# A change to a kernel

A Trainium2 kernel in raw Bass. Each change is traced through the code before it is run; then its result is given, and at the end why.

## The inputs

From the reference program:

~~~python
kernel_name = 'mk_flamingo_gated_d1_seqx_r8_8a0301'
~~~

The reference program's inputs, by name, type and shape:

~~~text
x: float32 [128, 64, 128]
ctx_1024: float32 [128, 64, 128]
g_xattn: float32 [1]
g_ffn: float32 [1]
L0_xattn_W_q: float32 [128, 128]
L0_xattn_b_q: float32 [128]
L0_xattn_W_k: float32 [128, 128]
L0_xattn_b_k: float32 [128]
L0_xattn_W_v: float32 [128, 128]
L0_xattn_b_v: float32 [128]
L0_xattn_W_o: float32 [128, 128]
L0_xattn_b_o: float32 [128]
L0_ffn_w_red: float32 [128, 16]
L0_ffn_wg: float32 [8, 16]
L0_ffn_W1: float32 [8, 128, 256]
L0_ffn_b1: float32 [8, 256]
L0_ffn_W2: float32 [8, 256, 128]
L0_ffn_b2: float32 [8, 128]
~~~

## The kernel

This version passes the check below. Parts that the changes do not touch are left out, as marked.

~~~python
from contextlib import ExitStack
import concourse.bass as bass
from concourse import mybir
ALU = mybir.AluOpType
ACT = mybir.ActivationFunctionType
F32 = mybir.dt.float32
BF16 = mybir.dt.bfloat16
U32 = mybir.dt.uint32
I32 = mybir.dt.int32
AX_X = mybir.AxisListType.X
P = 128
D = 128
H = 16
DK = D // H
S = 64
B = 128
N = B * S
CU = 4
CT = CU * P
NC = N // CT
NU = N // P
RT = 4
HI = H // RT
EPS = 1e-5
ISC = float(DK) ** -0.5
NE = 8
GD = 16
HID = 256
HH = HID // P
NT = (N + NE * (P - 1)) // P
RW = D + 4
R_RSTD, R_MEAN, R_GATE, R_ID = D, D + 1, D + 2, D + 3
ROWS = N + P
NB = 10
LAG1, LAG2, LAGV, LAGO = 4, 10, 11, 12
GROUPS = [(0, 16), (16, 32), (32, 48), (48, 64)]
T1 = (GROUPS[-1][0] * P - NE * (P - 1)) // P
T2 = NT - T1
SLOTS = NU + LAGO + 2
def x1_slot(c):
    return CU * c + CU - 1 + LAGO
def gate_slots(c):
    first = x1_slot(c) + 1
    if c == NC - 1:
        return first, first, first, first + 1, first + 1
    if c == NC - 2:
        return first, first + 1, first + 2, first + 3, first + 3
    return first, first + 1, first + 2, first + 3, first + 5
def route_slot(g):
    return gate_slots(GROUPS[g][1] // CU - 1)[4] + 1
def count_slot(g):
    r = route_slot(g)
    return r + 3 if r + 3 < CU * NC else r + 1
def gated_block(nc, x, ctx_in, g_xattn, g_ffn, W_q, b_q, W_k, b_k, W_v, b_v, W_o, b_o, w_red, wg, W1, b1, W2, b2, out):
    es = ExitStack()
    with es:
        def sb(name, shape, dt=F32):
            return es.enter_context(nc.sbuf_tensor(name, shape, dt))
        def pb(name, shape, dt=F32):
            return es.enter_context(nc.psum_tensor(name, shape, dt))
        def sem(name):
            return es.enter_context(nc.semaphore(name))
        x_t = x.rearrange("(t two) s d -> (two s) t d", two=2)
        c_t = ctx_in.rearrange("(t two) s d -> (two s) t d", two=2)
        out_rows = out.rearrange("b s d -> (b s) d")
        records = nc.dram_tensor("records", [NE * ROWS + P, RW], F32, kind="Internal").ap()
        b2_parts = nc.dram_tensor("b2_parts", [3, NE * D], BF16, kind="Internal").ap()
        ident = sb("ident", [P, P])
        wq, wk, wv, wo = (sb(n, [P, D]) for n in ("wq", "wk", "wv", "wo"))
        wqp, wkp = sb("wqp", [P, D]), sb("wkp", [P, D])
        brow, browp = sb("brow", [1, 2, D]), sb("browp", [1, 2, D])
        one = sb("one", [1, 1])
        b16 = sb("b16", [P, 2])
        bvc, bvb = sb("bvc", [P, 1]), sb("bvb", [P, D])
        bo, tgbo = sb("bo", [P, D]), sb("tgbo", [P, D])
        gx, tg, gf, tgf = (sb(n, [P, 1]) for n in ("gx", "tg", "gf", "tgf"))
        wo4 = sb("wo4", [P, 2, 2, D])
        swap = sb("swap", [P, P])
        bmask = sb("bmask", [P, 2])
        kz = sb("kz", [P, 48])
        usum = sb("usum", [P, 8])
        usel = sb("usel", [P, CU, S], BF16)
        imask = sb("imask", [P, HI], BF16)
        mhalf = sb("mhalf", [P, CU])
        wred, wredT = sb("wred", [P, GD]), sb("wredT", [GD, P])
        wgs, wgn, wg2 = (sb(n, [NE, GD]) for n in ("wgs", "wgn", "wg2"))
        wgT = sb("wgT", [GD, NE])
        nrm = sb("nrm", [NE, 4])
        wmean = sb("wmean", [GD, 2])
        wc = sb("wc", [P, NE])
        w1 = sb("w1", [P, NE, HID])
        w2 = sb("w2", [P, NE, HH, D])
        w1l = sb("w1l", [P, NE, HID])
        bw = sb("bw", [P, 8])
        bhl = sb("bhl", [P, 3, 8], BF16)
        br = sb("br", [P, 2, 8])
        b2s = sb("b2s", [P, NE, D], BF16)
        pick = sb("pick", [P, P], BF16)
        tri, ones = sb("tri", [P, P], BF16), sb("ones", [P, P], BF16)
        XR = sb("XR", [P, NU, RW])
        X = XR[:, :, 0:D]
        XC = [sb(f"XC{i}", [P, CU, D]) for i in range(2)]
        C = [sb(f"C{i}", [P, CU, D]) for i in range(2)]
        st, mv = sb("st", [P, CU, 6]), sb("mv", [P, CU, 2])
        ve, rstd = sb("ve", [P, CU]), sb("rstd", [P, CU])
        gst, gmv = sb("gst", [P, CU, 6]), sb("gmv", [P, CU, 2])
        gve, grstd = sb("gve", [P, CU]), sb("grstd", [P, CU])
        xn = sb("xn", [P, CU, D])
        xT, cT, xgT = sb("xT", [P, CT]), sb("cT", [P, CT]), sb("xgT", [P, CT])
        Qf = sb("Qf", [P, CT])
        qb = [sb(f"qb{i}", [P, CT], BF16) for i in range(2)]
        kb = sb("kb", [P, CT], BF16)
        kT = [sb(f"kT{i}", [P, CT]) for i in range(3)]
        Kd = [sb(f"Kd{i}", [P, HI, CT], BF16) for i in range(2)]
        Qd = [sb(f"Qd{i}", [P, HI, CT]) for i in range(3)]
        V = [sb(f"V{i}", [P, CU, H, 32]) for i in range(3)]
        mx = [sb(f"mx{i}", [P, RT, P // RT]) for i in range(2)]
        mS = [sb(f"mS{i}", [P, P], BF16) for i in range(2)]
        MD = [sb(f"MD{i}", [P, HI, P], BF16) for i in range(2)]
        PT = [sb(f"PT{i}", [P, H, S]) for i in range(2)]
        rec = sb("rec", [P, P])
        OT = [sb(f"OT{i}", [P, P]) for i in range(2)]
        rank, ebase = sb("rank", [P, NE]), sb("ebase", [P, NE])
        base = [sb(f"base{i}", [P, NE]) for i in range(len(GROUPS))]
        lg = sb("lg", [P, NU, NE])
        oh = sb("oh", [P, NU, NE], BF16)
        pos = sb("pos", [P, NU], U32)
        gn = max(b - a for a, b in GROUPS)
        ex, ey, ky = (sb(n, [P, gn, NE]) for n in ("ex", "ey", "ky"))
        col = sb("col", [P, 6, gn])
        cnt = sb("cnt", [P, gn + 1, NE])
        blank = sb("blank", [P, RW])
        eid, row = sb("eid", [P, NT], I32), sb("row", [P, NT], I32)
        tile_i, tile_no = sb("tile_i", [P, T1], I32), sb("tile_no", [P, T1])
        cmpt = sb("cmpt", [P, T1, NE])
        rowf, rsum = sb("rowf", [P, T1]), sb("rsum", [P, T1])
        tl = sb("tl", [P, 10, NE])
        ti = sb("ti", [P, 2, NE], I32)
        edge = sb("edge", [P, NE + 1])
        bpos = sb("bpos", [P, NE], I32)
        rr = [sb(f"rr{i}", [P, RW]) for i in range(NB)]
        fo = [sb(f"fo{i}", [P, D]) for i in range(NB)]
        fx = [sb(f"fx{i}", [P, D]) for i in range(2)]
        fxT = [sb(f"fxT{i}", [P, P]) for i in range(2)]
        fg = [sb(f"fg{i}", [P, HID]) for i in range(2)]
        fgT = [sb(f"fgT{i}", [P, HH, P]) for i in range(2)]
        sc = pb("sc", [P, RT, 512])
        pv = pb("pv", [P, 512])
        m0, m1, m2 = (pb(n, [P, 512]) for n in ("m0", "m1", "m2"))
        x_in = [sem(f"x_in{i}") for i in range(2)]
        c_in = [sem(f"c_in{i}") for i in range(2)]
        qk_in, w_in = sem("qk_in"), sem("w_in")
        we_in, bp_out, bs_in, w1_in, w1_ok = (sem(n) for n in ("we_in", "bp_out", "bs_in", "w1_in", "w1_ok"))
        ident_ok, const_ok, zero_v, zero_p = sem("ident_ok"), sem("const_ok"), sem("zero_v"), sem("zero_p")
        pstep = sem("pstep")
        kz_ok, perm_ok, brow_ok, bvb_ok, sel_ok = (sem(n) for n in ("kz_ok", "perm_ok", "brow_ok", "bvb_ok", "sel_ok"))
        bcol_ps, b16_ok, tg_ok, bvo_ps, tgbo_ok = (sem(n) for n in ("bcol_ps", "b16_ok", "tg_ok", "bvo_ps", "tgbo_ok"))
        nrm_ok, wgn_ok, wred_ps, wgn_ps, wgT_ok, wc_ps, wc_ok = (
            sem(n) for n in ("nrm_ok", "wgn_ok", "wred_ps", "wgn_ps", "wgT_ok", "wc_ps", "wc_ok"))
        bhl_ok = sem("bhl_ok")
        chain = sem("chain")
        st_ok, mv_ok, ve_ok, rstd_ok, xn_ok, xb_ok = (
            sem(n) for n in ("st_ok", "mv_ok", "ve_ok", "rstd_ok", "xn_ok", "xb_ok"))
        xT_ps, cT_ps, xT_sb, cT_sb = (sem(n) for n in ("xT_ps", "cT_ps", "xT_sb", "cT_sb"))
        q_ps, k_ps, v_ps = (sem(n) for n in ("q_ps", "k_ps", "v_ps"))
        qb_ok, qf_ok, kb_ok, kT_ok, v_ok = (sem(n) for n in ("qb_ok", "qf_ok", "kb_ok", "kT_ok", "v_ok"))
        kd_in = [sem(f"kd_in{i}") for i in range(2)]
        qd_in = [sem(f"qd_in{i}") for i in range(3)]
        md_ok = sem("md_ok")
        imask_ok, swap_ok, swap_ps, wo4_ok = (sem(n) for n in ("imask_ok", "swap_ok", "swap_ps", "wo4_ok"))
        s1_ps, mx_ok, mT_ps, mS_ok, s2_ps, pt_ok = (sem(n) for n in ("s1_ps", "mx_ok", "mT_ps", "mS_ok", "s2_ps", "pt_ok"))
        pv_ps, rec_ok, ot_ok, x1_ok = (sem(n) for n in ("pv_ps", "rec_ok", "ot_ok", "x1_ok"))
        gst_ok, gmv_ok, g_stat, g_rstd, g_pay, g_tr, g_xT, g_lg, g_lgv = (
            sem(n) for n in ("gst_ok", "gmv_ok", "g_stat", "g_rstd", "g_pay", "g_tr", "g_xT", "g_lg", "g_lgv"))
        diff_ok, ex_ok, oh_ok, cnt_ps, cnt_rd, pos_ok, gate_ok = (
            sem(n) for n in ("diff_ok", "ex_ok", "oh_ok", "cnt_ps", "cnt_rd", "pos_ok", "gate_ok"))
        rec_out, fill_out, blank_out = sem("rec_out"), sem("fill_out"), sem("blank_out")
        eid_ok, row_ok, bpos_ok = sem("eid_ok"), sem("row_ok"), sem("bpos_ok")
        r_in = [sem(f"r_in{i}") for i in range(NB)]
        scat = [sem(f"scat{i}") for i in range(NB)]
        f_xn, f_tr, f_xT, f_h, f_g, f_gtr, f_gT, f_o, f_out = (
            sem(n) for n in ("f_xn", "f_tr", "f_xT", "f_h", "f_g", "f_gtr", "f_gT", "f_o", "f_out"))
        NQK, NWI, NWE = 4, 8, 1 + NE
        def pv_turn(k):
            return k - LAGV + 1
        def block_of(t, b):
            return slice(32 * t, 32 * t + 32), slice(S * b, S * b + S)
        def tokens(n, b):
            u = n % CU
            return slice(P * u + S * b, P * u + S * b + S)
        gate_tr, gate_lg, gate_st, gate_mv = {}, {}, {}, {}
        for c in range(NC):
            a, m, t, l0, l1 = gate_slots(c)
            gate_st.setdefault(a, []).append(c)
            gate_mv.setdefault(m, []).append(c)
            gate_tr.setdefault(t, []).append(c)
            gate_lg.setdefault(l0, []).append((c, 0))
            gate_lg.setdefault(l1, []).append((c, 1))
        route_at = {route_slot(g): g for g in range(len(GROUPS))}
        count_at = {count_slot(g): g for g in range(len(GROUPS))}
        sends = {10: (3, 3), 11: (3, 3), 12: (2, 2), 14: (3, 3), 15: (4, 6), 17: (0, 9), 18: (0, 7)}
        def gate_banks(c):
            return {NC - 1: (m0, m1, m0), NC - 2: (m2, m2, m1)}.get(c, (m2, m2, m2))
        f_bank = (pv, m2)
        LAST = len(GROUPS) - 1
        PHASE2 = 3
        SEND0 = 5
        def first_of_four(i):
            return (i if i < T1 else i - T1) % 4 == 0
        def four(i):
            return range(i, min(i + 4, T1 if i < T1 else NT))
        block = es.enter_context(nc.Block())
        @block.sync
        def _(sp):
            def load_x(c):
                sp.dma_start(XC[c % 2][:, :, :], x_t[:, CU * c:CU * c + CU]).then_inc(x_in[c % 2], 16)
            def load_c(c):
                sp.dma_start(C[c % 2][:, :, :], c_t[:, CU * c:CU * c + CU]).then_inc(c_in[c % 2], 16)
            load_x(0)
            load_c(0)
            load_x(1)
            load_c(1)
            def weights(s):
                for e in range(2 * s - 2, 2 * s):
                    if 1 <= s < 5:
                        sp.dma_start(w1[:, e], W1[e]).then_inc(w1_in, 16)
                        sp.dma_start(w1l[:, e], W1[e, D - 1:D, :].to_broadcast([P, HID])).then_inc(w1_in, 16)
                for e in range(2 * s - 10, 2 * s - 8):
                    if 5 <= s < 9:
                        sp.dma_start(w2[:, e], W2.rearrange("e (m p) c -> e p m c", m=HH)[e]).then_inc(we_in, 16)
                if s == 5:
                    sp.wait_ge(bhl_ok, 1)
                    for r in range(3):
                        sp.dma_start(b2_parts[r].rearrange("(p b) -> p b", b=8), bhl[:, r, :]).then_inc(bp_out, 16)
                if s == 7:
                    sp.wait_ge(bp_out, 16 * 3)
                    sp.wait_ge(const_ok, 1)
                    sp.dma_start(b2s[0:3, :, :].rearrange("p e c -> p (e c)"), b2_parts).then_inc(bs_in, 16)
                if s == 9:
                    sp.wait_ge(w1_ok, 2)
                    sp.dma_start(w1[D - 1:D, :, :], b1.rearrange("(o e) h -> o e h", o=1)).then_inc(bs_in, 16)
            for s in range(NC):
                if s + 2 < NC:
                    sp.wait_ge(xn_ok, s + 1)
                    sp.wait_ge(xb_ok, s + 1)
                    load_x(s + 2)
                    sp.wait_ge(cT_ps, s + 1)
                    load_c(s + 2)
                sp.wait_ge(kb_ok, s + 1)
                if s < 2:
                    sp.wait_ge(zero_v, s + 1)
                else:
                    sp.wait_ge(s1_ps, CU * (s - 1))
                for i in range(HI):
                    sp.dma_start(Kd[s % 2][i::HI, i, :], kb[i::HI, :]).then_inc(kd_in[s % 2], 16)
                sp.wait_ge(qf_ok, s + 1)
                if s < 3:
                    sp.wait_ge(zero_v, s + 3)
                else:
                    sp.wait_ge(s2_ps, CU * (s - 2))
                for i in range(HI):
                    sp.dma_start(Qd[s % 3][i::HI, i, :], Qf[i::HI, :]).then_inc(qd_in[s % 3], 16)
                weights(s)
            row_of = {}
            def record(i):
                q = i % NB
                if i >= NB:
                    sp.wait_ge(scat[q], 16 * (i // NB))
                if first_of_four(i):
                    row_of.update(zip(four(i), nc.values_load_multi_w_load_instructions(
                        row[0:1, four(i).start:four(i).stop], (mybir.EngineType.SP,), min_val=0, max_val=NE * ROWS,
                        skip_runtime_bounds_check_because="a count of rows, cut at the blank block's first")[1]))
                sp.dma_start(rr[q][:, :], records[bass.ds(row_of.pop(i), P), :]).then_inc(r_in[q], 16)
            sp.wait_ge(row_ok, 1)
            sp.wait_ge(rec_out, 16 * GROUPS[LAST][0])
            for i in range(T1):
                record(i)
                e = (i - NB) // 2
                if i == NB:
                    sp.wait_ge(bpos_ok, 1)
                if (i - NB) % 2 == 0 and 0 <= e < NE:
                    r = sp.value_load(bpos[0:1, e:e + 1], min_val=0, max_val=NE * ROWS)
                    sp.dma_start(records[bass.ds(r, P), :], blank[:, :]).then_inc(blank_out, 16)
            sp.wait_ge(fill_out, 16)
            sp.wait_ge(blank_out, 16 * NE)
            sp.wait_ge(rec_out, 16 * NU)
            sp.wait_ge(row_ok, 2)
            for i in range(T1, NT):
                record(i)
            for q in range(NB):
                sp.wait_ge(scat[q], 16 * ((NT - 1 - q) // NB + 1))
        @block.gpsimd
        def _(pool):
            nc.gpsimd.memset(one[:, :], 1.0)
            nc.gpsimd.memset(mhalf[:, :], -0.5)
            nc.gpsimd.memset(ident[:, :], 0.0).then_inc(pstep, 1)
            pool.wait_ge(pstep, 1)
            nc.gpsimd.affine_select(out=ident[:, :], in_=ident[:, :], compare_op=ALU.not_equal, fill=1.0, base=0,
                                    pattern=[[-1, P]], channel_multiplier=1).then_inc(ident_ok, 1)
            def norm(c):
                pool.wait_ge(ve_ok, c + 1)
                nc.gpsimd.tensor_tensor(rstd[:, :], ve[:, :], mhalf[:, :], ALU.pow).then_inc(rstd_ok, 1)
                pool.wait_ge(rstd_ok, c + 1)
                if c >= 1:
                    pool.wait_ge(xT_ps, c)
                for u in range(CU):
                    i = nc.gpsimd.tensor_scalar(xn[:, u, :], XC[c % 2][:, u, :], mv[:, u, 0:1], rstd[:, u:u + 1],
                                                ALU.subtract, ALU.mult)
                i.then_inc(xn_ok, 1)
                if c == 0:
                    pool.wait_ge(tgbo_ok, 1)
                nc.gpsimd.tensor_tensor(X[:, CU * c:CU * c + CU, :], XC[c % 2][:, :, :],
                                        tgbo[:, :].rearrange("p (o d) -> p o d", o=1).to_broadcast([P, CU, D]),
                                        ALU.add).then_inc(xb_ok, 1)
            def gate_norm(c):
                pool.wait_ge(g_stat, c + 1)
                nc.gpsimd.tensor_tensor(grstd[:, :], gve[:, :], mhalf[:, :], ALU.pow).then_inc(g_rstd, 1)
                pool.wait_ge(g_rstd, c + 1)
                nc.gpsimd.tensor_copy(XR[:, CU * c:CU * c + CU, R_MEAN], gmv[:, :, 0])
                nc.gpsimd.tensor_copy(XR[:, CU * c:CU * c + CU, R_RSTD], grstd[:, :]).then_inc(g_pay, 1)
            def fold_bias(half):
                pool.wait_ge(w1_in, 16 * 2 * NE)
                r = slice(NE // 2 * half, NE // 2 * half + NE // 2)
                nc.gpsimd.tensor_tensor(w1[:, r, :], w1[:, r, :], w1l[:, r, :], ALU.subtract).then_inc(w1_ok, 1)
            def send(first, last):
                for u in range(first, last):
                    for g in range(len(GROUPS)):
                        if u == GROUPS[g][0]:
                            pool.wait_ge(pos_ok, g + 1)
                            pool.wait_ge(gate_ok, g + 1)
                    nc.gpsimd.indirect_dma_start(out=records, out_offset=bass.IndirectOffsetOnAxis(ap=pos[:, u:u + 1], axis=0),
                                                 in_=XR[:, u, :], in_offset=None).then_inc(rec_out, 16)
            nc.gpsimd.memset(V[0][:, :, :, :], 0.0).then_inc(zero_p, 1)
            norm(0)
            pool.wait_ge(nrm_ok, 1)
            nc.gpsimd.tensor_tensor(nrm[:, 1:2], nrm[:, 0:1], nrm[:, 3:4], ALU.pow).then_inc(nrm_ok, 1)
            nc.gpsimd.memset(V[1][:, :, :, :], 0.0).then_inc(zero_p, 1)
            nc.gpsimd.memset(V[2][:, :, :, :], 0.0).then_inc(zero_p, 1)
            def constants():
                nc.gpsimd.memset(tri[:, :], 1.0)
                nc.gpsimd.memset(ones[:, :], 1.0)
                nc.gpsimd.memset(blank[:, :], 0.0)
                nc.gpsimd.memset(b2s[:, :, :].bitcast(U32), 0)
                nc.gpsimd.memset(pick[:, :].bitcast(U32), 0)
                for e in range(NE):
                    nc.gpsimd.memset(rank[:, e:e + 1], float(NE - e))
                    nc.gpsimd.memset(ebase[:, e:e + 1], float(ROWS * e))
                nc.gpsimd.iota(tile_i[:, :], pattern=[[1, T1]], base=0, channel_multiplier=0)
                nc.gpsimd.iota(pos[:, :].bitcast(I32), pattern=[[P, NU]], base=0, channel_multiplier=1).then_inc(pstep, 1)
                pool.wait_ge(pstep, 2)
                nc.gpsimd.affine_select(out=tri[:, :], in_=tri[:, :], compare_op=ALU.is_gt, fill=0.0, base=0,
                                        pattern=[[1, P]], channel_multiplier=-1)
                nc.gpsimd.memset(pick[0:3, :], 1.0)
                nc.gpsimd.tensor_copy(tile_no[:, :], tile_i[:, :])
                nc.gpsimd.tensor_copy(XR[:, :, R_ID].bitcast(I32), pos[:, :].bitcast(I32))
                nc.gpsimd.memset(blank[:, R_ID:R_ID + 1].bitcast(I32), N).then_inc(const_ok, 1)
                pool.wait_ge(const_ok, 1)
                pool.dma_start(records[NE * ROWS:NE * ROWS + P, :], blank[:, :]).then_inc(fill_out, 16)
            def spread(c):
                pool.wait_ge(mS_ok, c + 1)
                if c == 0:
                    pool.wait_ge(imask_ok, 1)
                if c >= 2:
                    pool.wait_ge(s2_ps, CU * (c - 1))
                nc.gpsimd.tensor_tensor(MD[c % 2][:, :, :],
                                        mS[c % 2][:, :].rearrange("p (o t) -> p o t", o=1).to_broadcast([P, HI, P]),
                                        imask[:, :].rearrange("p (i o) -> p i o", o=1).to_broadcast([P, HI, P]),
                                        ALU.mult).then_inc(md_ok, 1)
            sent = 0
            for s in range(NC + 4):
                if 2 <= s < NC + 2:
                    spread(s - 2)
                before, behind = sends.get(s, (0, 0))
                if before:
                    send(sent, sent + before)
                if s + 1 < NC:
                    norm(s + 1)
                if s == 1:
                    constants()
                if s >= 4:
                    gate_norm(s - 4)
                if 6 <= s < 8:
                    fold_bias(s - 6)
                send(sent + before, sent + before + behind)
                sent += before + behind
            for i in range(NT):
                q = i % NB
                pool.wait_ge(f_out, i + 1)
                nc.gpsimd.indirect_dma_start(
                    out=out_rows, out_offset=bass.IndirectOffsetOnAxis(ap=rr[q][:, R_ID:R_ID + 1].bitcast(U32), axis=0),
                    in_=fo[q][:, :], in_offset=None, bounds_check=N - 1, oob_is_err=False).then_inc(scat[q], 16)
                u = GROUPS[LAST][0] + i - SEND0
                if GROUPS[LAST][0] <= u < NU:
                    send(u, u + 1)
        @block.scalar
        def _(act):
            act.dma_start(wk[:, :], W_k).then_inc(qk_in, 16)
            act.dma_start(wq[:, :], W_q).then_inc(qk_in, 16)
            for i, b_ in enumerate((b_q, b_k)):
                act.dma_start(brow[:, i, :], b_.rearrange("(o n) -> o n", o=1)).then_inc(qk_in, 16)
            act.dma_start(wv[:, :], W_v).then_inc(w_in, 16)
            act.dma_start(wo[:, :], W_o).then_inc(w_in, 16)
            act.dma_start(gx[:, :], g_xattn.rearrange("(o n) -> o n", o=1).to_broadcast([P, 1])).then_inc(w_in, 16)
            act.dma_start(gf[:, :], g_ffn.rearrange("(o n) -> o n", o=1).to_broadcast([P, 1])).then_inc(w_in, 16)
            act.dma_start(bvc[:, :], b_v.rearrange("(n o) -> n o", o=1)).then_inc(w_in, 16)
            act.dma_start(bo[:, :], b_o.rearrange("(o n) -> o n", o=1).to_broadcast([P, D])).then_inc(w_in, 16)
            act.dma_start(wred[:, :], w_red).then_inc(w_in, 16)
            act.dma_start(wgs[:, :], wg).then_inc(w_in, 16)
            act.dma_start(bw[:, :], b2.rearrange("e (a b) -> (e a) b", b=8)).then_inc(we_in, 16)
            act.wait_ge(w_in, 16 * NWI)
            nc.scalar.activation(tg[:, :], gx[:, :], ACT.Tanh)
            nc.scalar.activation(tgf[:, :], gf[:, :], ACT.Tanh).then_inc(tg_ok, 1)
            act.wait_ge(bcol_ps, 1)
            nc.scalar.mul(b16[:, 0:1], m2[:, 0:1], ISC)
            nc.scalar.activation(b16[:, 1:2], m2[:, 1:2], ACT.Copy).then_inc(b16_ok, 1)
            act.wait_ge(b16_ok, 1)
            for k in range(SLOTS):
                s, j = k // CU, k % CU
                n = k - LAG2
                if 0 <= n < NU:
                    act.wait_ge(s2_ps, n + 1)
                    act.wait_ge(mx_ok, min(k - LAG1 + 1, NU))
                    if n >= 2:
                        act.wait_ge(pv_ps, pv_turn(n - 2 + LAGV))
                    nc.scalar.activation(PT[n % 2][:, :, :].rearrange("p (t i) q -> p t (i q)", t=RT), sc[:, :, 256:512],
                                         ACT.Exp).then_inc(pt_ok, 1)
                if j == 0 and s < NC:
                    act.wait_ge(xT_ps, s + 1)
                    if s >= 1:
                        act.wait_ge(q_ps, s)
                    nc.scalar.activation(xT[:, :], m0[:, :], ACT.Copy).then_inc(xT_sb, 1)
                    act.wait_ge(cT_ps, s + 1)
                    if s >= 1:
                        act.wait_ge(v_ps, s)
                    nc.scalar.activation(cT[:, :], m1[:, :], ACT.Copy).then_inc(cT_sb, 1)
                if j == 1 and s < NC:
                    act.wait_ge(k_ps, s + 1)
                    if s >= 1:
                        act.wait_ge(kd_in[(s - 1) % 2], 16 * HI * ((s - 1) // 2 + 1))
                    nc.scalar.activation(kb[:, :], m1[:, :], ACT.Identity, bias=b16[:, 1:2]).then_inc(kb_ok, 1)
                    if s >= 3:
                        act.wait_ge(s2_ps, CU * (s - 2))
                    nc.scalar.activation(kT[s % 3][:, :], m1[:, :], ACT.Identity, bias=b16[:, 1:2]).then_inc(kT_ok, 1)
                if j == 2 and s < NC:
                    act.wait_ge(q_ps, s + 1)
                    if s >= 2:
                        act.wait_ge(s1_ps, CU * (s - 1))
                    nc.scalar.activation(qb[s % 2][:, :], m0[:, :], ACT.Identity, bias=b16[:, 0:1], scale=ISC).then_inc(qb_ok, 1)
                    if s >= 1:
                        act.wait_ge(qd_in[(s - 1) % 3], 16 * HI * ((s - 1) // 3 + 1))
                    nc.scalar.activation(Qf[:, :], m0[:, :], ACT.Identity, bias=b16[:, 0:1], scale=ISC).then_inc(qf_ok, 1)
                for c in gate_tr.get(k, ()):
                    act.wait_ge(g_tr, c + 1)
                    if c >= 1:
                        act.wait_ge(g_lg, 2 * c)
                    nc.scalar.activation(xgT[:, :], gate_banks(c)[0][:, :], ACT.Copy).then_inc(g_xT, 1)
                if j == 3 and s < NC:
                    act.wait_ge(v_ps, s + 1)
                    if s < 3:
                        act.wait_ge(zero_p, s + 1)
                    else:
                        act.wait_ge(pv_ps, pv_turn(CU * (s - 3) + CU - 1 + LAGV))
                    for b in range(2):
                        r = slice(S * b, S * b + S)
                        i = nc.scalar.activation(V[s % 3][r, :, :, DK * b:DK * b + DK].rearrange("p u h d -> p (u h) d"),
                                                 m1[r, :].rearrange("p (a d) -> p a d", d=DK), ACT.Copy)
                    i.then_inc(v_ok, 1)
                if j == 0 and 2 <= s < NC + 2:
                    act.wait_ge(mT_ps, s - 1)
                    if s >= 4:
                        act.wait_ge(md_ok, s - 3)
                    nc.scalar.activation(mS[s % 2][:, :], m2[:, 0:P], ACT.Copy, scale=-1.0).then_inc(mS_ok, 1)
                for c, half in gate_lg.get(k, ()):
                    act.wait_ge(g_lg, 2 * c + half + 1)
                    u = CU * c + 2 * half
                    nc.scalar.activation(lg[:, u:u + 2, :].rearrange("p u e -> p (u e)"), gate_banks(c)[1 + half][:, 16 * half:16 * half + 16],
                                         ACT.Copy).then_inc(g_lgv, 1)
                if k - 1 in route_at:
                    g = route_at[k - 1]
                    m = GROUPS[g][1] - GROUPS[g][0]
                    act.wait_ge(diff_ok, g + 1)
                    nc.scalar.activation(ey[:, 0:m, :], ex[:, 0:m, :], ACT.Exp).then_inc(ex_ok, 1)
            def last_gate():
                m = GROUPS[LAST][1] - GROUPS[LAST][0]
                act.wait_ge(diff_ok, LAST + 1)
                nc.scalar.activation(ey[:, 0:m, :], ex[:, 0:m, :], ACT.Exp).then_inc(ex_ok, 1)
            for k in range(NT + 1):
                if k == 1:
                    last_gate()
                if k < NT:
                    act.wait_ge(f_tr, k + 1)
                    if k >= 2:
                        act.wait_ge(f_h, k - 1)
                    nc.scalar.activation(fxT[k % 2][:, :], sc[:, k % 2, 0:P], ACT.Copy).then_inc(f_xT, 1)
                if k >= 1:
                    i = k - 1
                    act.wait_ge(f_h, i + 1)
                    if i >= 2:
                        act.wait_ge(f_gtr, i - 1)
                    nc.scalar.activation(fg[i % 2][:, :], sc[:, 2 + i % 2, 0:HID], ACT.Gelu).then_inc(f_g, 1)
        @block.vector
        def _(dve):
            vc = [0]
            def link(i):
                vc[0] += 1
                i.then_inc(chain, 1)
                dve.wait_ge(chain, vc[0])
            link(nc.vector.memset(kz[:, :], 0.0))
            nc.vector.memset(kz[0:S, 16:16 + DK], 1.0)
            nc.vector.memset(kz[S:P, 16 + DK:32], 1.0).then_inc(kz_ok, 1)
            for i in range(2):
                nc.vector.memset(Kd[i][:, :, :].bitcast(U32), 0).then_inc(zero_v, 1)
            nc.vector.memset(mx[0][:, :, :], 0.0)
            nc.vector.memset(mx[1][:, :, :], 0.0)
            nc.vector.memset(nrm[:, 3:4], 0.5)
            for i in range(2):
                nc.vector.memset(fx[i][:, D - 1:D], 1.0)
            dve.wait_ge(qk_in, 16 * NQK)
            for w, wp in ((wk, wkp), (wq, wqp)):
                nc.vector.tensor_copy(wp[:, :].rearrange("p (t d i) -> p t d i", t=RT, d=DK),
                                      w[:, :].rearrange("p (t i d) -> p t d i", t=RT, d=DK)).then_inc(perm_ok, 1)
            for i in range(2):
                b = nc.vector.tensor_copy(browp[:, i, :].rearrange("o (t d i) -> o t d i", t=RT, d=DK),
                                          brow[:, i, :].rearrange("o (t i d) -> o t d i", t=RT, d=DK))
            b.then_inc(brow_ok, 1)
            def stat(c):
                dve.wait_ge(x_in[c % 2], 16 * (c // 2 + 1))
                for u in range(CU):
                    i = nc.vector.bn_stats(st[:, u, :], XC[c % 2][:, u, :])
                i.then_inc(st_ok, 1)
            def stat_sum(c):
                dve.wait_ge(st_ok, c + 1)
                if c >= 1:
                    dve.wait_ge(xn_ok, c)
                for u in range(CU):
                    i = nc.vector.bn_aggr(mv[:, u, :], st[:, u, :])
                i.then_inc(mv_ok, 1)
                dve.wait_ge(mv_ok, c + 1)
                nc.vector.tensor_scalar_add(ve[:, :], mv[:, :, 1], EPS).then_inc(ve_ok, 1)
            stat(0)
            stat_sum(0)
            dve.wait_ge(w_in, 16 * NWI)
            nc.vector.tensor_copy(bvb[:, :], bvc[:, 0:1].to_broadcast([P, D])).then_inc(bvb_ok, 1)
# ... lines 544 to 551 left out
            def make_masks():
                dve.wait_ge(ident_ok, 1)
                with nc.allow_low_precision("zeros and ones"):
                    nc.vector.tensor_reduce(imask[:, :], ident[:, :].rearrange("p (a i) -> p i a", i=HI), AX_X,
                                            ALU.add).then_inc(imask_ok, 1)
                link(nc.vector.tensor_reduce(usum[:, :].rearrange("p (a o) -> p a o", o=1),
                                             ident[:, :].rearrange("p (t a i) -> p a t i", t=RT, i=HI),
                                             mybir.AxisListType.XY, ALU.add))
                nc.vector.tensor_copy(usel[:, :, :], usum[:, 0:CU].rearrange("p (u o) -> p u o", o=1).to_broadcast([P, CU, S])
                                      ).then_inc(sel_ok, 1)
# ... lines 562 to 575 left out
            def gate_weights():
                dve.wait_ge(nrm_ok, 2)
                link(nc.vector.tensor_scalar_max(nrm[:, 2:3], nrm[:, 1:2], 1e-4))
                link(nc.vector.reciprocal(nrm[:, 0:1], nrm[:, 2:3]))
                nc.vector.tensor_scalar(wgn[:, :], wgs[:, :], nrm[:, 0:1], None, ALU.mult).then_inc(wgn_ok, 1)
                dve.wait_ge(wred_ps, 1)
                link(nc.vector.tensor_copy(wredT[:, :], m2[0:GD, 0:P]))
                link(nc.vector.tensor_reduce(wmean[:, 0:1], wredT[:, :], AX_X, ALU.add))
                link(nc.vector.tensor_scalar_mul(wmean[:, 1:2], wmean[:, 0:1], 1.0 / D))
                nc.vector.tensor_scalar(wredT[:, :], wredT[:, :], wmean[:, 1:2], None, ALU.subtract).then_inc(wgT_ok, 1)
                dve.wait_ge(wgn_ps, 1)
                nc.vector.tensor_copy(wgT[:, :], m2[0:GD, 0:NE]).then_inc(wgT_ok, 1)
            def gate_weights_end():
                dve.wait_ge(wc_ps, 1)
                nc.vector.tensor_copy(wc[:, :], m2[:, 0:NE]).then_inc(wc_ok, 1)
            def split_biases():
                dve.wait_ge(we_in, 16)
                link(nc.vector.tensor_copy(bhl[:, 0, :], bw[:, :]))
                link(nc.vector.tensor_tensor(br[:, 0, :], bw[:, :], bhl[:, 0, :], ALU.subtract))
                link(nc.vector.tensor_copy(bhl[:, 1, :], br[:, 0, :]))
                link(nc.vector.tensor_tensor(br[:, 1, :], br[:, 0, :], bhl[:, 1, :], ALU.subtract))
                nc.vector.tensor_copy(bhl[:, 2, :], br[:, 1, :]).then_inc(bhl_ok, 1)
            def gate_stat(c):
                dve.wait_ge(x1_ok, CU * c + CU)
                for u in range(CU):
                    i = nc.vector.bn_stats(gst[:, u, :], X[:, CU * c + u, :])
                i.then_inc(gst_ok, 1)
            def gate_stat_sum(c):
                dve.wait_ge(gst_ok, c + 1)
                if c >= 1:
                    dve.wait_ge(g_pay, c)
                for u in range(CU):
                    i = nc.vector.bn_aggr(gmv[:, u, :], gst[:, u, :])
                i.then_inc(gmv_ok, 1)
                dve.wait_ge(gmv_ok, c + 1)
                nc.vector.tensor_scalar_add(gve[:, :], gmv[:, :, 1], EPS).then_inc(g_stat, 1)
            def wide(ap, m):
                return ap.rearrange("p (u o) -> p u o", o=1).to_broadcast([P, m, NE])
            def per_expert(ap, m):
                return ap.rearrange("p (o e) -> p o e", o=1).to_broadcast([P, m, NE])
            def route_peak(g):
                f, l = GROUPS[g]
                m = l - f
                e_, c_ = ex[:, 0:m, :], col[:, :, 0:m]
                dve.wait_ge(g_lgv, l // 2)
                dve.wait_ge(g_pay, l // CU)
                link(nc.vector.tensor_tensor(e_, lg[:, f:l, :], XR[:, f:l, R_RSTD:R_RSTD + 1].to_broadcast([P, m, NE]), ALU.mult))
                link(nc.vector.tensor_reduce(c_[:, 0], e_, AX_X, ALU.max))
                nc.vector.tensor_tensor(e_, e_, wide(c_[:, 0], m), ALU.subtract).then_inc(diff_ok, 1)
            def route_pick(g):
                f, l = GROUPS[g]
                m = l - f
                e_, k_, c_ = ex[:, 0:m, :], ky[:, 0:m, :], col[:, :, 0:m]
                dve.wait_ge(diff_ok, g + 1)
                link(nc.vector.tensor_single_scalar(k_, e_, 0.0, ALU.is_equal))
                link(nc.vector.tensor_tensor(k_, k_, per_expert(rank[:, :], m), ALU.mult))
                link(nc.vector.tensor_reduce(c_[:, 1], k_, AX_X, ALU.max))
                nc.vector.tensor_tensor(oh[:, f:l, :], k_, wide(c_[:, 1], m), ALU.is_equal).then_inc(oh_ok, 1)
            def route_count(g, counts):
                dve.wait_ge(cnt_ps, g + 1)
                m = GROUPS[g][1] - GROUPS[g][0]
                nc.vector.tensor_copy(cnt[:, 0:m + 1, :].rearrange("p u e -> p (u e)"), counts[:, 0:(m + 1) * NE]).then_inc(cnt_rd, 1)
            def route_place(g):
                f, l = GROUPS[g]
                m = l - f
                k_, c_ = ky[:, 0:m, :], col[:, :, 0:m]
                start = base[g - 1] if g else ebase
                dve.wait_ge(cnt_rd, g + 1)
                nc.vector.tensor_tensor(base[g][:, :], cnt[:, m, :], start[:, :], ALU.add)
                link(nc.vector.tensor_tensor(k_, cnt[:, 0:m, :], per_expert(start[:, :], m), ALU.add))
                link(nc.vector.tensor_tensor(k_, k_, oh[:, f:l, :], ALU.mult))
                link(nc.vector.tensor_reduce(c_[:, 2], k_, AX_X, ALU.add))
                nc.vector.tensor_copy(pos[:, f:l], c_[:, 2]).then_inc(pos_ok, 1)
            def route_gate(g):
                f, l = GROUPS[g]
                m = l - f
                c_ = col[:, :, 0:m]
                dve.wait_ge(ex_ok, g + 1)
                link(nc.vector.tensor_reduce(c_[:, 3], ey[:, 0:m, :], AX_X, ALU.add))
                link(nc.vector.reciprocal(c_[:, 4], c_[:, 3]))
                nc.vector.tensor_scalar(XR[:, f:l, R_GATE], c_[:, 4], tgf[:, 0:1], None, ALU.mult).then_inc(gate_ok, 1)
            def running(a, b):
                w = 1
                while w < NE:
                    nc.vector.tensor_copy(tl[:, b, 0:w], tl[:, a, 0:w])
                    link(nc.vector.tensor_tensor(tl[:, b, w:NE], tl[:, a, w:NE], tl[:, a, 0:NE - w], ALU.add))
                    a, b, w = b, a, 2 * w
                return a
            def whole(ap, up):
                link(nc.vector.tensor_single_scalar(ti[:, 1, :], ap, 7, ALU.arith_shift_right))
                link(nc.vector.tensor_copy(tl[:, up, :], ti[:, 1, :]))
            def tile_experts(first, count, ends):
                cm = cmpt[:, 0:count, :]
                link(nc.vector.tensor_tensor(cm, ends.rearrange("p (o e) -> p o e", o=1).to_broadcast([P, count, NE]),
                                             tile_no[:, 0:count].rearrange("p (t o) -> p t o", o=1).to_broadcast([P, count, NE]),
                                             ALU.is_le))
                link(nc.vector.tensor_reduce(rsum[:, 0:count], cm, AX_X, ALU.add))
                nc.vector.tensor_scalar_min(eid[:, first:first + count], rsum[:, 0:count], float(NE - 1)).then_inc(eid_ok, 1)
            def tile_rows(first, count, jumps, shift):
                cm = cmpt[:, 0:count, :]
                link(nc.vector.tensor_tensor(cm, cm, jumps.rearrange("p (o e) -> p o e", o=1).to_broadcast([P, count, NE]),
                                             ALU.mult))
                link(nc.vector.tensor_scalar(rowf[:, 0:count], tile_no[:, 0:count], float(P), shift, ALU.mult, ALU.add))
                dve.wait_ge(eid_ok, 1 if first == 0 else 2)
                link(nc.vector.tensor_reduce(rsum[:, 0:count], cm, AX_X, ALU.add))
                link(nc.vector.tensor_tensor(rowf[:, 0:count], rowf[:, 0:count], rsum[:, 0:count], ALU.add))
                nc.vector.tensor_scalar_min(row[:, first:first + count], rowf[:, 0:count], float(NE * ROWS)).then_inc(row_ok, 1)
# ... lines 683 to 775 left out
            def f_norm(i):
                q, p = i % NB, i % 2
                dve.wait_ge(r_in[q], 16 * (i // NB) + 16)
                if i >= 2:
                    dve.wait_ge(f_tr, i - 1)
                nc.vector.tensor_scalar(fx[p][:, 0:D - 1], rr[q][:, 0:D - 1], rr[q][:, R_MEAN:R_MEAN + 1], rr[q][:, R_RSTD:R_RSTD + 1],
                                        ALU.subtract, ALU.mult).then_inc(f_xn, 1)
            def f_turn(i):
                p = i % 2
                dve.wait_ge(f_gtr, i + 1)
                if i >= 2:
                    dve.wait_ge(f_o, i - 1)
                nc.vector.tensor_copy(fgT[p][:, :, :], f_bank[p][:, 0:HID].rearrange("p (m t) -> p m t", m=HH)).then_inc(f_gT, 1)
            def f_end(i):
                q = i % NB
                dve.wait_ge(f_o, i + 1)
                if i >= NB:
                    dve.wait_ge(scat[q], 16 * (i // NB))
                nc.vector.scalar_tensor_tensor(out=fo[q][:, :], in0=(m0, m1)[i % 2][:, 0:D], scalar=rr[q][:, R_GATE:R_GATE + 1],
                                               in1=rr[q][:, 0:D], op0=ALU.mult, op1=ALU.add).then_inc(f_out, 1)
# ... lines 796 to 816 left out
            def setup_attention():
                pe.wait_ge(brow_ok, 1)
                pe.wait_ge(pstep, 1)
                for g in range(2):
                    i = nc.tensor.matmul(m2[:, g:g + 1], browp[0:1, g, :], one[0:1, 0:1], start=True, stop=True)
                i.then_inc(bcol_ps, 1)
            def setup_out():
                pe.wait_ge(bvb_ok, 1)
                pe.wait_ge(b16_ok, 1)
                nc.tensor.matmul(m2[:, 128:128 + D], bvb[:, :], wo[:, :], start=True, stop=True).then_inc(bvo_ps, 1)
            def setup_wo():
                pe.wait_ge(swap_ok, 1)
                nc.tensor.matmul(pv[:, 0:D], swap[:, :], wo[:, :], start=True, stop=True).then_inc(swap_ps, 1)
            def setup_gate():
                pe.wait_ge(w_in, 16 * NWI)
                pe.wait_ge(tgbo_ok, 1)
                nc.tensor.transpose(m2[0:GD, 0:P], wred[:, :], ident[:, :]).then_inc(wred_ps, 1)
                pe.wait_ge(wgn_ok, 1)
                pe.wait_ge(wgT_ok, 1)
                nc.tensor.transpose(m2[0:GD, 0:NE], wgn[:, :], ident[0:NE, 0:NE]).then_inc(wgn_ps, 1)
            def setup_gate_end():
                pe.wait_ge(wgT_ok, 2)
                nc.tensor.matmul(m2[:, 0:NE], wredT[:, :], wgT[:, :], start=True, stop=True).then_inc(wc_ps, 1)
# ... lines 840 to 853 left out
            def scores1(n):
                c = n // CU
                for t in range(RT):
                    for b in range(2):
                        r, o = block_of(t, b)
                        m = nc.tensor.matmul(sc[o, t, 0:256].rearrange("p (i k) -> p i k", i=HI),
                                             qb[c % 2][r, tokens(n, b)], Kd[c % 2][r, :, tokens(n, b)],
                                             start=True, stop=True, skip_group_check=True)
                m.then_inc(s1_ps, 1)
            def peaks(k):
                n = k - LAG1
                if 0 <= n < NU:
                    c = n // CU
                    if n % CU == 0:
                        pe.wait_ge(qb_ok, c + 1)
                        pe.wait_ge(kd_in[c % 2], 16 * HI * (c // 2 + 1))
                    if n:
                        pe.wait_ge(mx_ok, n)
                    scores1(n)
# ... lines 873 to 887 left out
            def count(g, o):
                f, l = GROUPS[g]
                m = l - f
                pe.wait_ge(oh_ok, g + 1)
                nc.tensor.matmul(o[:, 0:m * NE], tri[:, :], oh[:, f:l, :].rearrange("p u e -> p (u e)"), start=True, stop=False,
                                 skip_group_check=True)
                for u in range(m):
                    i = nc.tensor.matmul(o[:, (u + 1) * NE:(m + 1) * NE].rearrange("p (w e) -> p w e", e=NE), ones[:, :],
                                         oh[:, f + u:f + u + 1, :].to_broadcast([P, m - u, NE]), start=False, stop=(u == m - 1),
                                         skip_group_check=True)
                i.then_inc(cnt_ps, 1)
# ... lines 899 to 951 left out
            def logits(c, half):
                o = gate_banks(c)[1 + half]
                pe.wait_ge(g_xT, c + 1)
                if o is not m2:
                    pe.wait_ge(v_ok, NC)
                    pe.wait_ge(g_lgv, 2 * c)
                elif half == 1:
                    pe.wait_ge(mS_ok, min(NC, c + 4))
                for u in range(2 * half, 2 * half + 2):
                    i = nc.tensor.matmul(o[:, NE * u:NE * u + NE], xgT[:, P * u:P * u + P], wc[:, :],
                                         start=True, stop=True, skip_group_check=True)
                i.then_inc(g_lg, 1)
# ... lines 964 to 1029 left out
            def f_rows(k):
                pe.wait_ge(f_xn, k + 1)
                nc.tensor.transpose(sc[:, k % 2, 0:P], fx[k % 2][:, :], ident[:, :]).then_inc(f_tr, 1)
            def f_hidden(k):
                p = k % 2
                pe.wait_ge(f_xT, k + 1)
                o = sc[:, 2 + p, 0:HID]
                nc.tensor.matmul(o, fxT[p][:, :], w1[:, bass.ds(e_of[k], 1), :].rearrange("p o h -> p (o h)"),
                                 start=True, stop=True, skip_group_check=True).then_inc(f_h, 1)
            def f_turn(k):
                p = k % 2
                pe.wait_ge(f_g, k + 1)
                if k == PHASE2 + 2:
                    pe.wait_ge(cnt_rd, LAST + 1)
                if k == PHASE2:
                    count(LAST, f_bank[p][:, 256:512])
                for m in range(HH):
                    i = nc.tensor.transpose(f_bank[p][:, P * m:P * m + P], fg[p][:, P * m:P * m + P], ident[:, :])
                i.then_inc(f_gtr, 1)
            def f_back(k):
                p = k % 2
                e = e_of.pop(k)
                pe.wait_ge(f_gT, k + 1)
                o = (m0, m1)[p][:, 0:D]
                nc.tensor.matmul(o, pick[:, :], b2s[:, bass.ds(e, 1), :].rearrange("p o c -> p (o c)"),
                                 start=True, stop=False, skip_group_check=True)
                for m in range(HH):
                    i = nc.tensor.matmul(o, fgT[p][:, m, :], w2[:, bass.ds(e, 1), m, :].rearrange("p o c -> p (o c)"),
                                         start=False, stop=(m == HH - 1), skip_group_check=True)
                i.then_inc(f_o, 1)
# ... lines 1060 to 1074 left out
_INS = ["x", "ctx_1024", "g_xattn", "g_ffn", "L0_xattn_W_q", "L0_xattn_b_q", "L0_xattn_W_k", "L0_xattn_b_k",
        "L0_xattn_W_v", "L0_xattn_b_v", "L0_xattn_W_o", "L0_xattn_b_o", "L0_ffn_w_red", "L0_ffn_wg",
        "L0_ffn_W1", "L0_ffn_b1", "L0_ffn_W2", "L0_ffn_b2"]
def kernel(**inputs):
# ... lines 1079 to 1084 left out
    for name in _INS:
        a = _np.ascontiguousarray(inputs[name])
        arrays[f"in_{name}"] = a
        args.append(nc.dram_tensor(f"in_{name}", a.shape, _mybir.dt.from_np(a.dtype), kind="ExternalInput").ap())
    args.append(nc.dram_tensor("out_0", (B, S, D), F32, kind="ExternalOutput").ap())
# ... lines 1090 to 1093 left out
~~~

## The check

Each version is built for the chip and then run in the instruction-level simulator with its race detector on. The run must end, and the outputs must be finite and agree with the reference within bounds. A version can fail by a data race, a semaphore race, a deadlock, NaN or inf, wrong values, a read of memory that it has not written, or a refusal by the build. The simulator fills memory that was never written with NaN and refuses most reads of bytes that still belong to an earlier tile.

## Change 1, to the kernel above

~~~diff
--- before.py
+++ after.py
@@ -28,7 +28,7 @@
 HID = 256
 HH = HID // P
 NT = (N + NE * (P - 1)) // P
-RW = D + 4
+RW = D + 16
 R_RSTD, R_MEAN, R_GATE, R_ID = D, D + 1, D + 2, D + 3
 ROWS = N + P
 NB = 10
~~~

### Trace

1. The diff has one hunk: `RW = D + 4` becomes `RW = D + 16`, so 132 becomes 144. `R_RSTD, R_MEAN, R_GATE, R_ID` remain 128, 129, 130, 131. Shapes touched: `XR` [128, 64, RW], `blank` [128, RW], ten `rr` [128, RW], and DRAM `records` [NE*ROWS+P, RW]. No semaphore, PSUM bank or loop bound changes.

2. Space: does the wider row still fit? `XR` goes from 64·132·4 = 33792 to 36864 bytes per partition (+3072), `blank` from 528 to 576 (+48), and `rr` from 5280 to 5760 (+480). Growth is 3600 bytes. The printed `sb` list sums to about 197300 bytes before, the largest being `XR`, `Qd` 24576, `V` 24576, and `w1`, `w2`, `w1l` at 8192 each. After, it is about 200900. The Trainium skill's SBUF page gives about 208 KiB usable, 212992 bytes. About 12000 bytes remain, enough for small padding on the many tiny tensors. The build has room.

3. Addressing: do the row indices still name rows? `records[bass.ds(r, P), :]` and `IndirectOffsetOnAxis(ap=pos[:, u:u + 1], axis=0)` index rows of `records`, whose width follows RW. The sources `XR[:, u, :]` and `blank[:, :]` and the destination `rr[q][:, :]` all have width 144. `ROWS = N + P` is independent of RW. Shapes agree on both sides of every printed record transfer.

4. Who writes columns 132..143 of `XR`? Printed writers are these. `norm` writes `X[:, CU * c:CU * c + CU, :]`, with `X = XR[:, :, 0:D]`, so columns 0..127. `gate_norm` writes `R_MEAN` and `R_RSTD`. `route_gate` writes `XR[:, f:l, R_GATE]`. `constants` writes `XR[:, :, R_ID].bitcast(I32)`. The attention result reaches the residual through code partly left out. Together the printed writers cover 0..131 exactly, which is the whole old row. No printed line memsets `XR` or names a column above `R_ID`.

5. Who reads those columns? In `send`, `in_=XR[:, u, :]` takes the full row. First trip: at s = 10, `sends` gives `before` 3, so u = 0, 1, 2 are sent after `pos_ok` and `gate_ok` reach 1. Each partition moves 144 elements, of which 12 have no writer. A middle trip such as u = 20 in group 1, and the last, u = 63 from the tail of the pool loop, have the same form. Every one of the 64 sends reads 12·4 = 48 bytes per partition with no printed writer.

6. Does `blank` have the same gap? `nc.gpsimd.memset(blank[:, :], 0.0)` covers all 144 columns, and `R_ID` is then overwritten with N. The fill and the eight boundary blocks are therefore fully defined.

7. Do the undefined values reach an output? `record(i)` loads 144 columns into `rr[q]`. `f_norm` reads `rr[q][:, 0:D - 1]`, `R_MEAN` and `R_RSTD`; `f_end` reads `R_GATE` and `0:D`; the scatter uses `R_ID`. None touches 132..143. So `out` stays finite and right numerically; the padding is dead payload. That excludes wrong values, and NaN in the output itself.

8. Does dead payload nevertheless break the check? The check lists a read of memory that the version has not written as a failure, and fills such bytes with NaN. The send DMA is an actual read of those bytes, then a write of them into `records`, whether or not later arithmetic uses them. Under the stated rule the first send, u = 0, is already the offence. Whether a plain copy of such bytes is caught is the remaining doubt.

9. Ordering: does the longer row upset any wait? `rec_out`, `blank_out`, `fill_out`, `r_in` and `scat` count DMAs at 16 each, independent of bytes. `sp.wait_ge(rec_out, 16 * GROUPS[LAST][0])` is still 768, reached by 48 sends. Each record is one contiguous row per partition, so descriptor counts stay small. Nothing races or hangs from this change.

10. Forecast: space, shapes, indices and semaphores hold. The fault expected first is the read of unwritten columns 132..143 of `XR` by `indirect_dma_start` in `send`, present on every schedule. The alternative is a pass, since those columns are never consumed, or a report of the same NaN in transit.

Verdict before the run: it reads memory that it has not written, or goes out of bounds (chance of passing: 33 in 100).

### Result

The version read memory that it had not written, or went out of bounds.

~~~text
RuntimeError: Attempt to read data for sbuf tensor XR (id: 52) accessed memory that's partially uninitialized
~~~

## Trying a fix

Steps 5 and 8 found it. The message's `XR` is the source `XR[:, u, :]` in `send`; "partially uninitialized" matches columns 132 to 143, which `RW = D + 16` added and step 4 found without a writer. One memset in `constants`, beside the `R_ID` copy, supplies them.

~~~diff
--- before.py
+++ after.py
@@ -353,4 +353,5 @@
                 nc.gpsimd.memset(pick[0:3, :], 1.0)
                 nc.gpsimd.tensor_copy(tile_no[:, :], tile_i[:, :])
+                nc.gpsimd.memset(XR[:, :, R_ID + 1:RW], 0.0)
                 nc.gpsimd.tensor_copy(XR[:, :, R_ID].bitcast(I32), pos[:, :].bitcast(I32))
                 nc.gpsimd.memset(blank[:, R_ID:R_ID + 1].bitcast(I32), N).then_inc(const_ok, 1)
~~~

The memset writes columns 132 to 143 of all 64 rows per partition at s = 1, before the increment of `const_ok` that the pool awaits; the first send comes at s = 10. Its columns overlap no other printed write, and no tensor or semaphore count is added. `blank` already covers its wider row. A small risk is a left-out line that assumes the old width. Chance of passing: 93 in 100.

The patched version passed the check.

The run confirms that the new memset closes the gap and that no second fault hid behind it; the patched version was not run on a chip. It cures the fault, adds no wait and keeps the 144-column row, giving up only one more Pool write. The memset could also stand beside that of `V[2]`, before `constants`, since the wait on `const_ok` covers it there too. The risk named for left-out lines did not show.

## Why change 1 failed

The deciding rule is the check's own: it refuses a read of memory that the version has not written, whether or not an output uses the value. Before the change the row ended at `R_ID`, so the printed writers filled all that `send` takes.

The `const_ok` increment sits on a later Pool memset over the same 128 partitions. Each core finishes its own share in order, so `pool.wait_ge(const_ok, 1)` covers the padding too.

On a chip the stale bytes would travel through `records` into `rr` and stop there, so by the code only the checker objects (not run).

The trace in hindsight. The forecast was right, by the true cause. Steps 4, 5 and 8 decided it and hold. The result settles the doubt of step 8: a plain copy of such bytes is refused, though no output uses them. Recounted: `XR` 33792 to 36864 bytes, growth 3600, 48 sends before the tail and 16 in it. Step 4 rested partly on left-out attention code; the message agrees with its reading. The trace named no second fault, and the patched version passed without showing one.

To carry over. When a record is widened with padding, list the writers of each new column before the first transfer that takes the full row; under this check a DMA of unwritten padding fails even if no later instruction uses it.
